# A change to a kernel

A Trainium2 kernel in raw Bass. Each change is traced through the code before it is run; then its result is given, and at the end why.

## The kernel

This version passes the check below. Parts that the changes do not touch are left out, as marked.

~~~python
from contextlib import ExitStack
import numpy as np
import concourse.bass as bass
from concourse import mybir
P = 128
F32 = mybir.dt.float32
F32R = mybir.dt.float32r
BF16 = mybir.dt.bfloat16
U32 = mybir.dt.uint32
I32 = mybir.dt.int32
ALU = mybir.AluOpType
ACT = mybir.ActivationFunctionType
AX = mybir.AxisListType
MIX = 0.6
EPS = 1e-5
def build(nc, x, ctx, g_xattn, g_ffn, mix_w, mix_b, wg, W, bias, out):
    B, S, H = x.shape
    D = ctx.shape[2]
    E = W.shape[0]
    N = B * S
    T = N // P
    K = H // P
    DC = D // P
    TB = S // P
    RING = 4
    assert (K, TB, DC) == (8, 8, 2) and T % RING == 0
    SLOTS = (N + E * (P - 1)) // P + 1
    assert SLOTS % RING == 0
    TAB = SLOTS + RING
    HALF = 512
    KH = K // 2
    G = 2 * K
    WP = 4
    NOBODY = 2 * N
    META = 4
    CG = 4
    NCG = T // CG
# ... lines 38 to 40 left out
    x1_rows = nc.dram_tensor("x1_rows", [N, H], F32, kind="Internal").ap()
    x1_t = x1_rows.rearrange("(b p c) h -> b c p h", b=B, c=TB)
    tok_rows = nc.dram_tensor("tok_rows", [N, META], F32, kind="Internal").ap()
    def tile_of(rows, t):
        return rows[bass.ds(t // TB, 1), bass.ds(t % TB, 1)].rearrange("b c p h -> (b c p) h")
    def group_of(rows, g):
        return rows[bass.ds(g // 2, 1), bass.ds(g % 2, 1)].rearrange("b a p h -> (b a p) h")
    w_blocks = W.rearrange("e (j p) h -> e j p h", p=P)
    st = ExitStack()
    with st:
        def sb(name, shape, dt=F32, where=st):
            return where.enter_context(nc.sbuf_tensor(name, shape, dt))
        def sem(name):
            return st.enter_context(nc.semaphore(name))
        ident = sb("ident", [P, P])
        w_raw = sb("w_raw", [P, K, H])
        bias_bc = sb("bias_bc", [P, 2, H])
        meta_gat = sb("meta_gat", [P, RING, META])
        slot_row = sb("slot_row", [P, TAB], U32)
        gather_row = sb("gather_row", [P, RING], U32)
        scatter_row = sb("scatter_row", [P, RING], U32)
        n_filled = sb("n_filled", [1, 1], I32)
        slot_tab = sb("slot_tab", [1, 2, TAB], I32)
        zone1 = ExitStack()
        with zone1:
            x_in = sb("x_in", [P, RING, H], F32, zone1)
            ctx_in = sb("ctx_in", [P, 2, CG * D], F32, zone1)
            ctx_tr = sb("ctx_tr", [P, CG, DC, P], F32, zone1)
            x1_tr = sb("x1_tr", [P, K, P], F32, zone1)
            zone1_end = nc.sbuf_base
        x_gat = sb("x_gat", [P, RING, H])
        xn = sb("xn", [P, H])
        xt_hi = sb("xt_hi", [P, K, P], F32R)
        xt_lo = sb("xt_lo", [P, K, P], F32R)
        res = sb("res", [P, 2, H])
        assert zone1_end <= nc.sbuf_base
        zone2 = ExitStack()
        with zone2:
            sb("even_weights", [P, 2, K, H], F32, zone2)
            tiles_zone = ExitStack()
            with tiles_zone:
                x1 = sb("x1", [P, RING, H], F32, tiles_zone)
                sig = sb("sig", [P, 2, H], F32, tiles_zone)
                sj = sb("sj", [P, 2, P, TB], F32, tiles_zone)
                tiles_end = nc.sbuf_base
            lane_hot = sb("lane_hot", [P, T, P], F32, zone2)
            slot_hot = sb("slot_hot", [P, T, TAB], F32, zone2)
            slot_val = sb("slot_val", [P, T, TAB], F32, zone2)
            sb("gap", [P, (tiles_end - nc.sbuf_base) // 4], F32, zone2)
            def sa(name, shape, dt=F32):
                return sb(name, shape, dt, zone2)
            ones = sa("ones", [P, P])
            ones_bf = sa("ones_bf", [P, P], BF16)
            rank_f = sa("rank_f", [P, P])
            rank_w = sa("rank_w", [P, P], BF16)
            wcol = sa("wcol", [P, 2 * DC])
            wj_bc = sa("wj_bc", [P, DC, P])
            gates = sa("gates", [P, 3])
            th = sa("th", [P, 2])
            c_sig = sa("c_sig", [P, 1])
            c_ln = sa("c_ln", [P, 1])
            half_b = sa("half_b", [P, 1])
            minus_half = sa("minus_half", [P, T])
            wg_sb = sa("wg_sb", [P, K, E])
            wg_mean = sa("wg_mean", [P, E])
            wg_c = sa("wg_c", [P, K, E])
            ln_raw = sa("ln_raw", [P, RING, 2, 6])
            ln_mv = sa("ln_mv", [P, RING, 2])
            ln_rs = sa("ln_rs", [P, RING, 4])
            ln_b = sa("ln_b", [P, RING])
            x1_raw = sa("x1_raw", [P, RING, 2, 6])
            si = sa("si", [P, T])
            mv_ring = sa("mv_ring", [P, RING, 2])
            x1_mv = sa("x1_mv", [P, T, 2])
            iota_lane = sa("iota_lane", [P, P])
            iota_slot = sa("iota_slot", [P, TAB])
            iota_full = sa("iota_full", [P, T])
            iota_pick = sa("iota_pick", [P, E])
            pick = sa("pick", [P, E, T])
            onehot = sa("onehot", [P, E, T], BF16)
            scaled = sa("scaled", [P, E, T])
            upto = sa("upto", [P, E, T])
            place = sa("place", [P, E, T])
            seg = sa("seg", [P, E, T])
            full = sa("full", [P, E, T])
            top = sa("top", [P, T])
            top_pick = sa("top_pick", [P, T])
            esum = sa("esum", [P, T])
            rstd = sa("rstd", [P, T])
            pos = sa("pos", [P, T], I32)
            slot = sa("slot", [P, T], I32)
            lane = sa("lane", [P, T], I32)
            row = sa("row", [P, T])
            tok = sa("tok", [P, T, META])
            n_slots = sa("n_slots", [P, E])
            slot_end = sa("slot_end", [P, E])
            slot_start = sa("slot_start", [P, E])
            first_slot = sa("first_slot", [1, E])
            cmp_a = sa("cmp_a", [1, TAB, E])
            cmp_b = sa("cmp_b", [1, TAB, E])
            tab_f = sa("tab_f", [1, 3, TAB])
            zone2_end = nc.sbuf_base
        wt = sb("wt", [P, 2, 2, K, H], F32R)
        assert zone2_end <= nc.sbuf_base
        bank = [st.enter_context(nc.psum_tensor(f"bank{i}", [P, HALF], F32)) for i in range(8)]
        out_ps = bank[0:2]
        xt_ps = bank[2:4]
        w_ps = bank[4:8]
        ctx_ps, sj_ps, si_ps, mean_ps, lg_ps = bank[0:2], bank[4], bank[5], bank[6], bank[7]
        rank_ps, total_ps = bank[0][:, 0:E * T], bank[0][:, E * T:2 * E * T]
        row_ps = bank[1]
        x_landed = [sem(f"x_landed{r}") for r in range(RING)]
        ctx_landed = [sem(f"ctx_landed{r}") for r in range(2)]
        x1_stored = [sem(f"x1_stored{r}") for r in range(RING)]
        w_landed = [sem(f"w_landed{j}") for j in range(K)]
        row_landed = [sem(f"row_landed{r}") for r in range(RING)]
        row_stored = [sem(f"row_stored{r}") for r in range(2)]
        meta_landed = [sem(f"meta_landed{r}") for r in range(RING)]
        gates_landed = sem("gates_landed")
        wcol_landed = sem("wcol_landed")
        wg_landed = sem("wg_landed")
        bias_landed = sem("bias_landed")
        tok_stored = sem("tok_stored")
        pool_step = sem("pool_step")
        dve_step = sem("dve_step")
        pool_passed = sem("pool_passed")
        dve_passed = sem("dve_passed")
        masks_ready = sem("masks_ready")
        tanh_ready = sem("tanh_ready")
        scales_ready = sem("scales_ready")
        wj_ready = sem("wj_ready")
        mean_ready = sem("mean_ready")
        wgc_ready = sem("wgc_ready")
        ctx_turned = sem("ctx_turned")
        ctx_copied = sem("ctx_copied")
        sj_summed = sem("sj_summed")
        sj_ready = sem("sj_ready")
        sig_ready = sem("sig_ready")
        raw_ready = sem("raw_ready")
        mv_ready = sem("mv_ready")
        lin_ready = sem("lin_ready")
        x1_ready = sem("x1_ready")
        raw1_ready = sem("raw1_ready")
        mv1_ready = sem("mv1_ready")
        mv_kept = sem("mv_kept")
        x1_turned = sem("x1_turned")
        x1_copied = sem("x1_copied")
        logits_ready = sem("logits_ready")
        iotas_ready = sem("iotas_ready")
        onehot_ready = sem("onehot_ready")
        less_max = sem("less_max")
        rstd_ready = sem("rstd_ready")
        scaled_ready = sem("scaled_ready")
        exp_ready = sem("exp_ready")
        gate_ready = sem("gate_ready")
        ranks_ready = sem("ranks_ready")
        slots_ready = sem("slots_ready")
        hot_ready = sem("hot_ready")
        rows_summed = sem("rows_summed")
        rows_ready = sem("rows_ready")
        slots_told = sem("slots_told")
        w_turned = sem("w_turned")
        w_hi_ready = sem("w_hi_ready")
        w_lo_ready = sem("w_lo_ready")
        xn_ready = sem("xn_ready")
        xt_turned = [sem(f"xt_turned{g}") for g in range(2)]
# ... lines 207 to 213 left out
        LAST = T // RING - 1
        CTX_LOOPS = NCG - 2
        Q = T // 4
        W0_FIRST, W0_SECOND = 2, 4
        @block.sync
        def _(sp):
# ... lines 220 to 223 left out
            sp.dma_start(gates[:, 2:3], mix_b.unsqueeze(0).to_broadcast([P, 1])).then_inc(gates_landed, 16)
            with nc.allow_non_contiguous_dma(reason="512 weights, once, as columns"):
                sp.dma_start(wcol[:, :], mix_w.rearrange("a (c p) -> p (a c)", p=P)).then_inc(wcol_landed, 16)
            for r in range(RING):
# ... lines 228 to 230 left out
            sp.dma_start(ctx_in[:, 0, :], group_of(ctx_t, 2)).then_inc(ctx_landed[0], 16)
            def tiles(i, ctx_par=None, more_x=True):
                for r in range(RING):
                    t = RING * i + r
                    sp.wait_ge(x1_ready, t + 1)
                    if more_x:
                        sp.dma_start(x_in[:, r, :], tile_of(x_t, t + RING)).then_inc(x_landed[r], 16)
                    sp.dma_start(tile_of(x1_t, t), x1[:, r, :]).then_inc(x1_stored[r], 16)
                    if r == 0 and ctx_par is not None:
                        sp.wait_ge(ctx_turned, i + 2)
                        sp.dma_start(ctx_in[:, ctx_par, :], group_of(ctx_t, i + 3)).then_inc(ctx_landed[ctx_par], 16)
                    if isinstance(i, int) and i >= LAST - 1:
                        j = RING * (i - LAST + 1) + r
                        sp.dma_start(w_raw[:, j, :], w_blocks[0, j]).then_inc(w_landed[j], 16)
# ... lines 245 to 255 left out
            def load_weights(e):
                for j in range(K):
                    sp.wait_ge(w_turned, G * (e - 1) + 2 * j + 2)
                    sp.dma_start(w_raw[:, j, :], w_blocks[e, j]).then_inc(w_landed[j], 16)
            def load_bias(e):
                sp.wait_ge(w_lo_ready, G * e + 1)
                sp.dma_start(bias_bc[:, bass.ds(e % 2, 1), :].rearrange("p a h -> p (a h)"),
                             bias[bass.ds(e, 1), :].to_broadcast([P, H])).then_inc(bias_landed, 16)
            load_weights(1)
            with sp.Fori(1, E - 1) as e:
# ... lines 266 to 269 left out
        def _(pool):
            steps = [0]
            def link(ins):
                steps[0] += 1
                ins.then_inc(pool_step, 1)
                pool.wait_ge(pool_step, steps[0])
# ... lines 276 to 282 left out
            link(nc.gpsimd.affine_select(out=rank_f[:, :], in_=ones[:, :], compare_op=ALU.is_gt, fill=0.0,
                                         base=0, pattern=[[1, P]], channel_multiplier=-1))
            nc.gpsimd.tensor_scalar(rank_w[:, :], rank_f[:, :], -1.0, None, ALU.add).then_inc(masks_ready, 1)
            pool.wait_ge(scales_ready, 1)
            def settled(done, value):
                pool.wait_ge(done, value)
                pool.sem_inc(pool_passed, 1)
            def linear(t, r):
                first = steps[0] + 5 * t
                settled(mv_ready, t + 1)
                nc.gpsimd.tensor_scalar(ln_rs[:, r, 0:1], ln_mv[:, r, 1:2], EPS, None, ALU.add).then_inc(pool_step, 1)
                settled(pool_step, first + 1)
                nc.gpsimd.tensor_tensor(ln_rs[:, r, 1:2], ln_rs[:, r, 0:1], minus_half[:, 0:1],
# ... lines 296 to 299 left out
                settled(pool_step, first + 3)
                nc.gpsimd.tensor_scalar(ln_rs[:, r, 3:4], ln_rs[:, r, 2:3], 1.0, None, ALU.add).then_inc(pool_step, 1)
                nc.gpsimd.tensor_scalar(ln_b[:, r:r + 1], ln_mv[:, r, 0:1], ln_rs[:, r, 2:3], -1.0,
                                        ALU.mult, ALU.mult).then_inc(pool_step, 1)
# ... lines 304 to 314 left out
            nc.gpsimd.iota(row[:, :].rearrange("p (b c) -> p b c", c=TB), [[S, B], [1, TB]], base=-NOBODY,
                           channel_multiplier=TB, allow_small_or_imprecise_dtypes=True).then_inc(iotas_ready, 1)
            with pool.Fori(0, T // RING) as i:
                for r in range(RING):
# ... lines 319 to 324 left out
            link(nc.gpsimd.tensor_tensor(tok[:, :, 2], x1_mv[:, :, 0], rstd[:, :], ALU.mult))
            nc.gpsimd.tensor_scalar(tok[:, :, 2], tok[:, :, 2], -1.0, None, ALU.mult).then_inc(rstd_ready, 1)
            pool.wait_ge(less_max, 1)
            nc.gpsimd.tensor_tensor(scaled[:, :, :], scaled[:, :, :], rstd[:, :].unsqueeze(1).to_broadcast([P, E, T]),
# ... lines 329 to 337 left out
            def gather(t, r, nth):
                nc.gpsimd.tensor_copy(gather_row[:, r:r + 1], slot_row[:, bass.ds(t, 1)]).then_inc(pool_step, 1)
                settled(pool_step, base + nth + 1)
                nc.gpsimd.indirect_dma_start(
                    out=x_gat[:, r, :], out_offset=None, in_=x1_rows,
                    in_offset=bass.IndirectOffsetOnAxis(ap=gather_row[:, r:r + 1], axis=0),
                    bounds_check=N - 1, oob_is_err=False).then_inc(row_landed[r], 16)
                nc.gpsimd.indirect_dma_start(
                    out=meta_gat[:, r, :], out_offset=None, in_=tok_rows,
                    in_offset=bass.IndirectOffsetOnAxis(ap=gather_row[:, r:r + 1], axis=0),
                    bounds_check=N - 1, oob_is_err=False).then_inc(meta_landed[r], 16)
            def scatter(t, r, nth):
                nc.gpsimd.tensor_copy(scatter_row[:, r:r + 1], slot_row[:, bass.ds(t, 1)]).then_inc(pool_step, 1)
                settled(pool_step, base + nth + 1)
                nc.gpsimd.indirect_dma_start(
                    out=out_rows, out_offset=bass.IndirectOffsetOnAxis(ap=scatter_row[:, r:r + 1], axis=0),
                    in_=res[:, r % 2, :], in_offset=None,
                    bounds_check=N - 1, oob_is_err=False).then_inc(row_stored[r % 2], 16)
            AHEAD = RING - 1
            for r in range(AHEAD):
                gather(r, r, r)
            pool.wait_ge(slots_told, 1)
            with pool.Fori(0, SLOTS // RING) as i:
                for r in range(RING):
                    t = RING * i + r
                    kind = pool.value_load(slot_tab[0:1, 0, bass.ds(t, 1)], min_val=0, max_val=2)
                    with pool.If(kind > 0):
                        settled(res_ready[1], t)
                        gather(t + AHEAD, (r + AHEAD) % RING, AHEAD + 2 * t)
                        pool.wait_ge(res_ready[0], t + 1)
                        settled(res_ready[1], t + 1)
                        scatter(t, r, AHEAD + 2 * t + 1)
                    with pool.Else():
                        pool.nop()
            filled = pool.value_load(n_filled[0:1, 0:1], min_val=E, max_val=SLOTS - 1)
# ... lines 373 to 375 left out
        def _(act):
            act.wait_ge(gates_landed, 48)
            nc.scalar.activation(th[:, :], gates[:, 0:2], ACT.Tanh).then_inc(tanh_ready, 1)
            def ctx_copy(g):
                act.wait_ge(ctx_turned, g + 1)
                for b in range(2):
                    last = nc.scalar.activation(
                        ctx_tr[:, 2 * b:2 * b + 2, :, :].rearrange("p c d n -> p (c d n)"), ctx_ps[b][:, :], ACT.Copy)
                last.then_inc(ctx_copied, 1)
            def sj_copy(g):
                act.wait_ge(sj_summed, g + 1)
                nc.scalar.activation(
                    sj[:, bass.ds((g // 2) % 2, 1), :, bass.ds(CG * (g % 2), CG)].rearrange("p a n c -> p c (a n)"),
                    sj_ps[:, :].rearrange("p (c n) -> p c n", c=CG), ACT.Identity, bias=half_b[:, 0:1])
                nc.scalar.activation(si[:, bass.ds(CG * g, CG)], si_ps[:, 0:CG], ACT.Identity,
                                     bias=half_b[:, 0:1]).then_inc(sj_ready, 1)
            def sigmoid(t, r):
                act.wait_ge(sj_ready, 2 * (t // TB) + 2)
                nc.scalar.activation(
                    sig[:, r % 2, :], sj[:, bass.ds((t // TB) % 2, 1), :, :].rearrange("p a n c -> p (a n c)"),
                    ACT.Sigmoid, bias=si[:, bass.ds(t, 1)]).then_inc(sig_ready, 1)
            act.wait_ge(scales_ready, 1)
            for g in range(2):
                ctx_copy(g)
                sj_copy(g)
            sigmoid(0, 0)
            def tiles(i, more_ctx, last=False):
                for r in range(RING):
                    t = RING * i + r
                    if more_ctx and r == 0:
                        ctx_copy(i + 2)
                    if not (last and r == RING - 1):
                        act.wait_ge(x1_ready, t)
                        sigmoid(t + 1, (r + 1) % RING)
                    if more_ctx and r == 1:
                        sj_copy(i + 2)
                    for g in range(2):
                        act.wait_ge(x1_turned, 2 * t + g + 1)
                        nc.scalar.activation(x1_tr[:, KH * g:KH * (g + 1), :].rearrange("p k n -> p (k n)"),
                                             xt_ps[g][:, :], ACT.Copy).then_inc(x1_copied, 1)
            with act.Fori(0, CTX_LOOPS) as i:
                tiles(i, True)
            for i in range(CTX_LOOPS, LAST):
                tiles(i, False)
            tiles(LAST, False, last=True)
            def cut_high(e, g, par):
                act.wait_ge(w_turned, G * e + g + 1)
                j, kh = g // 2, g % 2
                nc.scalar.activation(
                    wt[:, bass.ds(par, 1), 0, KH * kh:KH * (kh + 1), P * j:P * (j + 1)]
                    .rearrange("p a k o -> p (a k) o"),
                    w_ps[g % WP][:, :].rearrange("p (k o) -> p k o", k=KH), ACT.Copy).then_inc(w_hi_ready, 1)
            def normalise(t, r):
                act.wait_ge(row_landed[r], 16 * ((t - r) // RING + 1))
                act.wait_ge(meta_landed[r], 16 * ((t - r) // RING + 1))
                nc.scalar.activation(xn[:, :], x_gat[:, r, :], ACT.Identity,
                                     bias=meta_gat[:, r, 2:3], scale=meta_gat[:, r, 1:2]).then_inc(xn_ready, 1)
            def xt_high(t, g, first=False):
                act.wait_ge(xt_turned[g], t + 1)
                if not first:
                    act.wait_ge(xt_used if g == 0 else sum_ready[1], t)
                nc.scalar.activation(xt_hi[:, KH * g:KH * (g + 1), :].rearrange("p k n -> p (k n)"),
                                     xt_ps[g][:, :], ACT.Copy).then_inc(xt_hi_ready[g], 1)
            for g in range(WP):
                cut_high(0, g, 0)
            act.wait_ge(scaled_ready, 1)
            nc.scalar.activation(scaled[:, :, :], scaled[:, :, :], ACT.Exp).then_inc(exp_ready, 1)
            for g in range(WP, 12):
# ... lines 444 to 447 left out
            for g in range(2):
                xt_high(0, g, first=True)
            act.wait_ge(slots_told, 1)
            with act.Fori(0, SLOTS // RING) as i:
                for r in range(RING):
                    t = RING * i + r
                    kind = act.value_load(slot_tab[0:1, 0, bass.ds(t, 1)], min_val=0, max_val=2)
                    with act.If(kind > 1):
                        e = act.value_load(slot_tab[0:1, 1, bass.ds(t, 1)], min_val=0, max_val=E - 1)
                        par = act.snap((e + 1) % 2)
                        normalise(t + 1, (r + 1) % RING)
                        for g in range(12):
                            cut_high(e + 1, g, par)
                        xt_high(t + 1, 0)
                        for g in range(12, G):
                            cut_high(e + 1, g, par)
                        xt_high(t + 1, 1)
                    with act.Else():
                        with act.If(kind > 0):
                            normalise(t + 1, (r + 1) % RING)
# ... lines 468 to 473 left out
        def _(dve):
            steps = [0]
            def link(ins):
                steps[0] += 1
                ins.then_inc(dve_step, 1)
                dve.wait_ge(dve_step, steps[0])
            dve.wait_ge(tanh_ready, 1)
            nc.vector.tensor_scalar(c_sig[:, :], th[:, 0:1], MIX, None, ALU.mult)
            nc.vector.tensor_scalar(c_ln[:, :], th[:, 0:1], 1.0 - MIX, None, ALU.mult)
            nc.vector.tensor_scalar(half_b[:, :], gates[:, 2:3], 0.5, None, ALU.mult).then_inc(scales_ready, 1)
            dve.wait_ge(wcol_landed, 16)
            for c in range(DC):
                last = nc.vector.tensor_copy(wj_bc[:, c, :], wcol[:, DC + c:DC + c + 1].to_broadcast([P, P]))
            last.then_inc(wj_ready, 1)
            dve.wait_ge(mean_ready, 1)
            link(nc.vector.tensor_reduce(wg_mean[:, :], mean_ps[:, 0:K * E].rearrange("p (k e) -> p e k", k=K),
# ... lines 490 to 494 left out
            def settled(done, value):
                dve.wait_ge(done, value)
                dve.sem_inc(dve_passed, 1)
            def stats(t, r):
                dve.wait_ge(x_landed[r], 16 * ((t - r) // RING + 1))
                nc.vector.bn_stats(ln_raw[:, r, 0, :], x_in[:, r, 0:HALF])
                nc.vector.bn_stats(ln_raw[:, r, 1, :], x_in[:, r, HALF:H]).then_inc(raw_ready, 1)
            def moments(t, r):
                settled(raw_ready, t + 1)
                nc.vector.bn_aggr(ln_mv[:, r, :], ln_raw[:, r, :, :].rearrange("p a b -> p (a b)")).then_inc(mv_ready, 1)
            def tiles(i, last=False):
                for r in range(RING):
                    t = RING * i + r
                    ahead = not (last and r >= RING - 2)
                    dve.wait_ge(sig_ready, t + 1)
                    dve.wait_ge(lin_ready, t + 1)
                    dve.wait_ge(x1_stored[r], 16 * ((t - r) // RING))
                    nc.vector.scalar_tensor_tensor(out=x1[:, r, :], in0=sig[:, r % 2, :], scalar=c_sig[:, 0:1],
                                                   in1=x_in[:, r, :], op0=ALU.mult, op1=ALU.add).then_inc(x1_ready, 1)
                    if ahead:
                        stats(t + 2, (r + 2) % RING)
                    dve.wait_ge(x1_ready, t + 1)
                    nc.vector.bn_stats(x1_raw[:, r, 0, :], x1[:, r, 0:HALF])
                    nc.vector.bn_stats(x1_raw[:, r, 1, :], x1[:, r, HALF:H]).then_inc(raw1_ready, 1)
                    if ahead:
                        moments(t + 2, (r + 2) % RING)
                    settled(raw1_ready, t + 1)
                    nc.vector.bn_aggr(mv_ring[:, r, :],
                                      x1_raw[:, r, :, :].rearrange("p a b -> p (a b)")).then_inc(mv1_ready, 1)
                dve.wait_ge(mv1_ready, RING * i + RING)
                nc.vector.tensor_copy(x1_mv[:, bass.ds(RING * i, RING), :], mv_ring[:, :, :]).then_inc(mv_kept, 1)
            for t in range(2):
                stats(t, t)
                moments(t, t)
            with dve.Fori(0, LAST) as i:
                tiles(i)
            tiles(LAST, last=True)
            def cut_low(e, g, par):
                dve.wait_ge(w_hi_ready, G * e + g + 1)
                j, kh = g // 2, g % 2
                where = wt[:, bass.ds(par, 1), :, KH * kh:KH * (kh + 1), P * j:P * (j + 1)]
                nc.vector.tensor_tensor(where[:, :, 1].rearrange("p a k o -> p (a k) o"),
                                        w_ps[g % WP][:, :].rearrange("p (k o) -> p k o", k=KH),
                                        where[:, :, 0].rearrange("p a k o -> p (a k) o").bitcast(F32),
                                        ALU.subtract).then_inc(w_lo_ready, 1)
            def mark(ins):
                steps[0] += 1
                ins.then_inc(dve_step, 1)
                return steps[0]
            def after(step):
                dve.wait_ge(dve_step, step)
            def by_token(ap):
                return ap.rearrange("p e t -> p t e")
            def per_token(ap):
                return ap.unsqueeze(1).to_broadcast([P, E, T])
            products = lg_ps[:, 0:E * T].rearrange("p (e t) -> p e t", e=E)
            link(nc.vector.memset(seg[:, :, :], 1.0))
            link(nc.vector.memset(seg[:, :, 0:1], 0.0))
            dve.wait_ge(logits_ready, T)
            link(nc.vector.reduce_max(top[:, :], by_token(products), AX.X))
            link(nc.vector.tensor_tensor(pick[:, :, :], products, per_token(top[:, :]), ALU.is_equal))
            dve.wait_ge(iotas_ready, 1)
            link(nc.vector.tensor_tensor(pick[:, :, :], pick[:, :, :],
                                         iota_pick[:, :].unsqueeze(2).to_broadcast([P, E, T]), ALU.mult))
            link(nc.vector.reduce_max(top_pick[:, :], by_token(pick[:, :, :]), AX.X))
            nc.vector.tensor_tensor(onehot[:, :, :], pick[:, :, :], per_token(top_pick[:, :]),
                                    ALU.is_equal).then_inc(onehot_ready, 1)
            nc.vector.tensor_tensor(scaled[:, :, :], products, per_token(top[:, :]), ALU.subtract).then_inc(less_max, 1)
            for g in range(W0_FIRST):
                cut_low(0, g, 0)
            dve.wait_ge(ranks_ready, 1)
            link(nc.vector.tensor_tensor_scan(upto[:, :, :].rearrange("p e t -> p (e t)"),
                                              seg[:, :, :].rearrange("p e t -> p (e t)"),
                                              total_ps, 0.0, ALU.mult, ALU.add))
            counted = mark(nc.vector.tensor_tensor(full[:, :, :], upto[:, :, T - 1:T].to_broadcast([P, E, T]),
                                                   iota_full[:, :].unsqueeze(1).to_broadcast([P, E, T]), ALU.is_gt))
            placed = mark(nc.vector.tensor_tensor(place[:, :, :], upto[:, :, :],
# ... lines 572 to 580 left out
            link(nc.vector.tensor_tensor(place[:, :, :], place[:, :, :], onehot[:, :, :], ALU.mult))
            with nc.allow_low_precision("whole numbers below 2**13"):
                link(nc.vector.reduce_sum(pos[:, :], by_token(place[:, :, :]), AX.X))
            for r in range(RING):
                dve.wait_ge(x1_stored[r], 16 * (T // RING))
            link(nc.vector.tensor_scalar(slot[:, :], pos[:, :], 7, None, ALU.arith_shift_right))
            nc.vector.tensor_scalar(lane[:, :], pos[:, :], P - 1, None, ALU.bitwise_and).then_inc(slots_ready, 1)
            dve.wait_ge(exp_ready, 1)
            link(nc.vector.reduce_sum(esum[:, :], by_token(scaled[:, :, :]), AX.X))
            link(nc.vector.reciprocal(esum[:, :], esum[:, :]))
            dve.wait_ge(rstd_ready, 1)
            nc.vector.tensor_scalar(tok[:, :, 0], esum[:, :], th[:, 1:2], None, ALU.mult).then_inc(gate_ready, 1)
            link(nc.vector.tensor_tensor(slot_hot[:, :, :], iota_slot[:, :].unsqueeze(1).to_broadcast([P, T, TAB]),
                                         slot[:, :].unsqueeze(2).to_broadcast([P, T, TAB]), ALU.is_equal))
# ... lines 595 to 619 left out
            link(nc.vector.reduce_sum(tab_f[:, 0, :], cmp_a[:, :, :], AX.X))
            nc.vector.tensor_scalar(slot_tab[:, 1, :], tab_f[:, 0, :], -1.0, None, ALU.add).then_inc(slots_told, 1)
            def xt_low(t, g):
                dve.wait_ge(xt_hi_ready[g], t + 1)
                nc.vector.tensor_tensor(xt_lo[:, KH * g:KH * (g + 1), :].rearrange("p k n -> p (k n)"),
                                        xt_ps[g][:, :],
                                        xt_hi[:, KH * g:KH * (g + 1), :].rearrange("p k n -> p (k n)").bitcast(F32),
                                        ALU.subtract).then_inc(xt_ready[g], 1)
            def finish(i, r, t, h, par):
                cols = slice(HALF * h, HALF * (h + 1))
                if h == 0:
                    dve.wait_ge(row_stored[r % 2], 32 * i + 16 * (r // 2))
                dve.wait_ge(sum_ready[h], t + 1)
                nc.vector.tensor_tensor(res[:, r % 2, cols], out_ps[h][:, :],
                                        bias_bc[:, bass.ds(par, 1), cols].rearrange("p a o -> p (a o)"),
                                        ALU.add).then_inc(biased, 1)
                dve.wait_ge(biased, 2 * t + h + 1)
                nc.vector.scalar_tensor_tensor(out=res[:, r % 2, cols], in0=res[:, r % 2, cols],
                                               scalar=meta_gat[:, r, 0:1], in1=x_gat[:, r, cols],
                                               op0=ALU.mult, op1=ALU.add).then_inc(res_ready[h], 1)
            for g in range(W0_SECOND, G):
                cut_low(0, g, 0)
            for g in range(2):
                xt_low(0, g)
            with dve.Fori(0, SLOTS // RING) as i:
                for r in range(RING):
                    t = RING * i + r
                    kind = dve.value_load(slot_tab[0:1, 0, bass.ds(t, 1)], min_val=0, max_val=2)
                    e = dve.value_load(slot_tab[0:1, 1, bass.ds(t, 1)], min_val=0, max_val=E - 1)
                    par = dve.snap(e % 2)
                    with dve.If(kind > 1):
                        nxt = dve.snap((e + 1) % 2)
                        dve.wait_ge(bias_landed, 16 * e + 16)
                        for g in range(8):
                            cut_low(e + 1, g, nxt)
                        finish(i, r, t, 0, par)
                        for g in range(8, 12):
                            cut_low(e + 1, g, nxt)
# ... lines 658 to 660 left out
                        xt_low(t + 1, 1)
                        finish(i, r, t, 1, par)
                    with dve.Else():
                        with dve.If(kind > 0):
                            dve.wait_ge(bias_landed, 16 * e + 16)
                            finish(i, r, t, 0, par)
                            for g in range(2):
                                xt_low(t + 1, g)
                            finish(i, r, t, 1, par)
                        with dve.Else():
                            dve.nop()
                        dve.nop()
        @block.tensor
        def _(pe):
            pe.wait_ge(masks_ready, 1)
            pe.wait_ge(wg_landed, 16)
            nc.tensor.matmul(mean_ps[:, 0:K * E], ones[:, :], wg_sb[:, :, :].rearrange("p k e -> p (k e)"),
                             start=True, stop=True).then_inc(mean_ready, 1)
            pe.wait_ge(wj_ready, 1)
            def turn_context(g, par):
                pe.wait_ge(ctx_landed[par], 16 * ((g - par) // 2 + 1))
                for c in range(CG):
                    for d in range(DC):
                        last = nc.tensor.transpose(ctx_ps[c // 2][:, P * (2 * (c % 2) + d):P * (2 * (c % 2) + d + 1)],
                                                   ctx_in[:, par, D * c + P * d:D * c + P * (d + 1)], ident[:, :])
                last.then_inc(ctx_turned, 1)
            def sum_context(g):
                pe.wait_ge(ctx_copied, g + 1)
                for d in range(DC):
                    nc.tensor.matmul(sj_ps[:, :].rearrange("p (c n) -> p c n", c=CG), wj_bc[:, d, :],
                                     ctx_tr[:, :, d, :], start=(d == 0), stop=(d == DC - 1))
                for c in range(CG):
                    for d in range(DC):
                        last = nc.tensor.matmul(si_ps[:, c:c + 1], ctx_tr[:, c, d, :], wcol[:, d:d + 1],
                                                start=(d == 0), stop=(d == DC - 1))
                last.then_inc(sj_summed, 1)
            for g in range(2):
                turn_context(g, g)
                pe.wait_ge(sj_ready, g)
                sum_context(g)
            pe.wait_ge(wgc_ready, 1)
            def tiles(i, ctx_par=None):
                for r in range(RING):
                    t = RING * i + r
                    if ctx_par is not None and r == 0:
                        turn_context(i + 2, ctx_par)
                    if ctx_par is not None and r == 1:
                        pe.wait_ge(sj_ready, i + 2)
                        sum_context(i + 2)
                    pe.wait_ge(x1_ready, t + 1)
                    for g in range(2):
                        for k in range(KH):
                            last = nc.tensor.transpose(xt_ps[g][:, P * k:P * (k + 1)],
                                                       x1[:, r, P * (KH * g + k):P * (KH * g + k + 1)], ident[:, :])
                        last.then_inc(x1_turned, 1)
                    pe.wait_ge(x1_copied, 2 * t + 2)
                    for k in range(K):
                        last = nc.tensor.matmul(
                            lg_ps[:, 0:E * T].rearrange("p (e t) -> p e t", e=E)[:, :, bass.ds(t, 1)]
                            .rearrange("p e a -> p (e a)"),
                            x1_tr[:, k, :], wg_c[:, k, :], start=(k == 0), stop=(k == K - 1))
                    last.then_inc(logits_ready, 1)
            with pe.Fori(0, CTX_LOOPS // 2) as ii:
                tiles(2 * ii, 0)
                tiles(2 * ii + 1, 1)
            for i in range(CTX_LOOPS, LAST + 1):
                tiles(i)
            def weight_group(e, g):
                j, kh = g // 2, g % 2
                if kh == 0:
                    pe.wait_ge(w_landed[j], 16 * e + 16)
                for k in range(KH):
                    c = KH * kh + k
                    last = nc.tensor.transpose(w_ps[g % WP][:, P * k:P * (k + 1)], w_raw[:, j, P * c:P * (c + 1)],
                                               ident[:, :])
                last.then_inc(w_turned, 1)
            def weight_groups(low, high):
                for g in range(low, high):
                    if g >= WP:
                        pe.wait_ge(w_lo_ready, g - WP + 1)
                    weight_group(0, g)
            pe.wait_ge(sj_ready, NCG)
            weight_groups(0, WP - 1)
            pe.wait_ge(onehot_ready, 1)
            hot = onehot[:, :, :].rearrange("p e t -> p (e t)")
            nc.tensor.matmul(rank_ps, rank_w[:, :], hot, start=True, stop=True)
            nc.tensor.matmul(total_ps, ones_bf[:, :], hot, start=True, stop=True).then_inc(ranks_ready, 1)
            pe.wait_ge(less_max, 1)
            weight_groups(WP - 1, WP + W0_FIRST)
            for q in range(4):
                pe.wait_ge(hot_ready, q + 1)
                for t in range(Q * q, Q * (q + 1)):
                    last = nc.tensor.matmul(row_ps[:, 0:TAB], lane_hot[:, t, :], slot_val[:, t, :],
                                            start=(t == 0), stop=(t == T - 1))
            last.then_inc(rows_summed, 1)
            weight_groups(WP + W0_FIRST, G)
            def turn(t):
                pe.wait_ge(xn_ready, t + 1)
                for g in range(2):
                    for k in range(KH):
                        last = nc.tensor.transpose(xt_ps[g][:, P * k:P * (k + 1)],
                                                   xn[:, P * (KH * g + k):P * (KH * g + k + 1)], ident[:, :])
                    last.then_inc(xt_turned[g], 1)
            def multiply(t, e, par, prepare):
                pe.wait_ge(w_lo_ready, G * e + G)
                for h in range(2):
# ... lines 767 to 769 left out
                    for k in range(K):
                        if h == 0 and k % KH == 0:
                            pe.wait_ge(xt_ready[k // KH], t + 1)
                        for n, (xs, part) in enumerate(((xt_hi, 0), (xt_hi, 1), (xt_lo, 0))):
                            last = nc.tensor.matmul(
                                out_ps[h][:, :], xs[:, k, :],
                                wt[:, bass.ds(par, 1), part, k, HALF * h:HALF * (h + 1)]
                                .rearrange("p a o -> p (a o)"),
                                start=(k == 0 and n == 0), stop=(k == K - 1 and n == 2))
                        if k == K - 1:
                            last.then_inc(sum_ready[h], 1)
                        if h == 1 and k == KH - 1:
                            last.then_inc(xt_used, 1)
                        if prepare:
                            g = K * h + k
# ... lines 785 to 800 left out
def kernel(**inputs):
# ... lines 802 to 806 left out
    for name in names:
        a = np.ascontiguousarray(inputs[name])
        arrays[f"in_{name}"] = a
        args.append(nc.dram_tensor(f"in_{name}", a.shape, mybir.dt.from_np(a.dtype), kind="ExternalInput").ap())
    shape = inputs["x"].shape
    args.append(nc.dram_tensor("out_x", shape, F32, kind="ExternalOutput").ap())
# ... lines 813 to 816 left out
~~~

## The check

Each version is built for the chip and then run in the instruction-level simulator with its race detector on. The run must end, and the outputs must be finite and agree with the reference within bounds. A version can fail by a data race, a semaphore race, a deadlock, NaN or inf, wrong values, a read of memory that it has not written, or a refusal by the build. The simulator fills memory that was never written with NaN and refuses most reads of bytes that still belong to an earlier tile.

## Change 1, to the kernel above

~~~diff
--- before.py
+++ after.py
@@ -66,7 +66,7 @@
             x_in = sb("x_in", [P, RING, H], F32, zone1)
             ctx_in = sb("ctx_in", [P, 2, CG * D], F32, zone1)
             ctx_tr = sb("ctx_tr", [P, CG, DC, P], F32, zone1)
-            x1_tr = sb("x1_tr", [P, K, P], F32, zone1)
+            x1_tr = sb("x1_tr", [P, 2, K, P], F32, zone1)
             zone1_end = nc.sbuf_base
         x_gat = sb("x_gat", [P, RING, H])
         xn = sb("xn", [P, H])
@@ -110,6 +110,7 @@
             ln_b = sa("ln_b", [P, RING])
             x1_raw = sa("x1_raw", [P, RING, 2, 6])
             si = sa("si", [P, T])
+            lgt = sa("lgt", [E, 2, RING, P])
             mv_ring = sa("mv_ring", [P, RING, 2])
             x1_mv = sa("x1_mv", [P, T, 2])
             iota_lane = sa("iota_lane", [P, P])
@@ -146,7 +147,7 @@
         out_ps = bank[0:2]
         xt_ps = bank[2:4]
         w_ps = bank[4:8]
-        ctx_ps, sj_ps, si_ps, mean_ps, lg_ps = bank[0:2], bank[4], bank[5], bank[6], bank[7]
+        ctx_ps, sj_ps, lgt_ps, si_ps, mean_ps, lg_ps = bank[0:2], bank[4], bank[5], bank[6], bank[5], bank[7]
         rank_ps, total_ps = bank[0][:, 0:E * T], bank[0][:, E * T:2 * E * T]
         row_ps = bank[1]
         x_landed = [sem(f"x_landed{r}") for r in range(RING)]
@@ -185,6 +186,8 @@
         mv_kept = sem("mv_kept")
         x1_turned = sem("x1_turned")
         x1_copied = sem("x1_copied")
+        lgt_summed = sem("lgt_summed")
+        lgt_copied = sem("lgt_copied")
         logits_ready = sem("logits_ready")
         iotas_ready = sem("iotas_ready")
         onehot_ready = sem("onehot_ready")
@@ -399,25 +402,33 @@
                 ctx_copy(g)
                 sj_copy(g)
             sigmoid(0, 0)
-            def tiles(i, more_ctx, last=False):
+            def lgt_copy(i):
+                act.wait_ge(lgt_summed, RING * i + RING)
+                nc.scalar.activation(lgt[:, bass.ds(i % 2, 1), :, :].rearrange("e a t n -> e (a t n)"),
+                                     lgt_ps[0:E, :], ACT.Copy).then_inc(lgt_copied, 1)
+            def tiles(i, more_ctx, first=False, last=False):
                 for r in range(RING):
                     t = RING * i + r
-                    if more_ctx and r == 0:
-                        ctx_copy(i + 2)
                     if not (last and r == RING - 1):
                         act.wait_ge(x1_ready, t)
                         sigmoid(t + 1, (r + 1) % RING)
+                    if r == 0 and not first:
+                        lgt_copy(i - 1)
                     if more_ctx and r == 1:
+                        ctx_copy(i + 2)
+                    if more_ctx and r == 3:
                         sj_copy(i + 2)
                     for g in range(2):
                         act.wait_ge(x1_turned, 2 * t + g + 1)
-                        nc.scalar.activation(x1_tr[:, KH * g:KH * (g + 1), :].rearrange("p k n -> p (k n)"),
+                        nc.scalar.activation(x1_tr[:, r % 2, KH * g:KH * (g + 1), :].rearrange("p k n -> p (k n)"),
                                              xt_ps[g][:, :], ACT.Copy).then_inc(x1_copied, 1)
-            with act.Fori(0, CTX_LOOPS) as i:
+            tiles(0, True, first=True)
+            with act.Fori(1, CTX_LOOPS) as i:
                 tiles(i, True)
             for i in range(CTX_LOOPS, LAST):
                 tiles(i, False)
             tiles(LAST, False, last=True)
+            lgt_copy(LAST)
             def cut_high(e, g, par):
                 act.wait_ge(w_turned, G * e + g + 1)
                 j, kh = g // 2, g % 2
@@ -550,7 +561,7 @@
             products = lg_ps[:, 0:E * T].rearrange("p (e t) -> p e t", e=E)
             link(nc.vector.memset(seg[:, :, :], 1.0))
             link(nc.vector.memset(seg[:, :, 0:1], 0.0))
-            dve.wait_ge(logits_ready, T)
+            dve.wait_ge(logits_ready, T // RING)
             link(nc.vector.reduce_max(top[:, :], by_token(products), AX.X))
             link(nc.vector.tensor_tensor(pick[:, :, :], products, per_token(top[:, :]), ALU.is_equal))
             dve.wait_ge(iotas_ready, 1)
@@ -684,11 +695,12 @@
                         last = nc.tensor.transpose(ctx_ps[c // 2][:, P * (2 * (c % 2) + d):P * (2 * (c % 2) + d + 1)],
                                                    ctx_in[:, par, D * c + P * d:D * c + P * (d + 1)], ident[:, :])
                 last.then_inc(ctx_turned, 1)
-            def sum_context(g):
+            def sum_sj(g):
                 pe.wait_ge(ctx_copied, g + 1)
                 for d in range(DC):
                     nc.tensor.matmul(sj_ps[:, :].rearrange("p (c n) -> p c n", c=CG), wj_bc[:, d, :],
                                      ctx_tr[:, :, d, :], start=(d == 0), stop=(d == DC - 1))
+            def sum_si(g):
                 for c in range(CG):
                     for d in range(DC):
                         last = nc.tensor.matmul(si_ps[:, c:c + 1], ctx_tr[:, c, d, :], wcol[:, d:d + 1],
@@ -697,34 +709,51 @@
             for g in range(2):
                 turn_context(g, g)
                 pe.wait_ge(sj_ready, g)
-                sum_context(g)
+                sum_sj(g)
+                sum_si(g)
             pe.wait_ge(wgc_ready, 1)
-            def tiles(i, ctx_par=None):
+            def router_by_token(i, par):
+                pe.wait_ge(lgt_copied, i + 1)
+                for r in range(RING):
+                    last = nc.tensor.matmul(
+                        lg_ps[:, 0:E * T].rearrange("p (e t) -> p e t", e=E)[:, :, bass.ds(RING * i + r, 1)]
+                        .rearrange("p e a -> p (e a)"),
+                        lgt[:, par, r, :], ident[0:E, 0:E], start=True, stop=True)
+                last.then_inc(logits_ready, 1)
+            def tiles(i, par, more_ctx=True, first=False):
                 for r in range(RING):
                     t = RING * i + r
-                    if ctx_par is not None and r == 0:
-                        turn_context(i + 2, ctx_par)
-                    if ctx_par is not None and r == 1:
-                        pe.wait_ge(sj_ready, i + 2)
-                        sum_context(i + 2)
                     pe.wait_ge(x1_ready, t + 1)
                     for g in range(2):
                         for k in range(KH):
                             last = nc.tensor.transpose(xt_ps[g][:, P * k:P * (k + 1)],
                                                        x1[:, r, P * (KH * g + k):P * (KH * g + k + 1)], ident[:, :])
                         last.then_inc(x1_turned, 1)
+                    if more_ctx:
+                        if r == 0:
+                            turn_context(i + 2, par)
+                        if r == 1:
+                            pe.wait_ge(sj_ready, i + 2)
+                            sum_sj(i + 2)
+                        if r == 2:
+                            sum_si(i + 2)
+                    if r == 3 and not first:
+                        router_by_token(i - 1, 1 - par)
+                    if r == 0 and not first:
+                        pe.wait_ge(lgt_copied, i)
                     pe.wait_ge(x1_copied, 2 * t + 2)
                     for k in range(K):
-                        last = nc.tensor.matmul(
-                            lg_ps[:, 0:E * T].rearrange("p (e t) -> p e t", e=E)[:, :, bass.ds(t, 1)]
-                            .rearrange("p e a -> p (e a)"),
-                            x1_tr[:, k, :], wg_c[:, k, :], start=(k == 0), stop=(k == K - 1))
-                    last.then_inc(logits_ready, 1)
-            with pe.Fori(0, CTX_LOOPS // 2) as ii:
+                        last = nc.tensor.matmul(lgt_ps[0:E, P * r:P * (r + 1)], wg_c[:, k, :], x1_tr[:, r % 2, k, :],
+                                                start=(k == 0), stop=(k == K - 1))
+                    last.then_inc(lgt_summed, 1)
+            tiles(0, 0, first=True)
+            tiles(1, 1)
+            with pe.Fori(1, CTX_LOOPS // 2) as ii:
                 tiles(2 * ii, 0)
                 tiles(2 * ii + 1, 1)
             for i in range(CTX_LOOPS, LAST + 1):
-                tiles(i)
+                tiles(i, i % 2, more_ctx=False)
+            router_by_token(LAST, LAST % 2)
             def weight_group(e, g):
                 j, kh = g // 2, g % 2
                 if kh == 0:
@@ -740,6 +769,7 @@
                         pe.wait_ge(w_lo_ready, g - WP + 1)
                     weight_group(0, g)
             pe.wait_ge(sj_ready, NCG)
+            pe.wait_ge(lgt_copied, T // RING)
             weight_groups(0, WP - 1)
             pe.wait_ge(onehot_ready, 1)
             hot = onehot[:, :, :].rearrange("p e t -> p (e t)")
~~~

### Trace

1. The diff, hunk by hunk.
 - `x1_tr` becomes `[P, 2, K, P]` in zone1.
 - `lgt` `[E, 2, RING, P]` is new in zone2.
 - PSUM names move: `lgt_ps` and `mean_ps` take bank 5, `si_ps` takes bank 6; `sj_ps` keeps bank 4 and `lg_ps` bank 7.
 - Semaphores `lgt_summed` and `lgt_copied` are new.
 - ScalarE: `lgt_copy` is added, `ctx_copy` moves from r=0 to r=1 and behind `sigmoid`, `sj_copy` moves from r=1 to r=3, tile group 0 is peeled, and there is a trailing `lgt_copy(LAST)`.
 - VectorE waits for `logits_ready` at `T // RING` instead of `T`.
 - TensorE: `sum_context` is split into `sum_sj` (r=1) and `sum_si` (r=2). `turn_context` follows the x1 transposes. Logits are formed transposed in `lgt_ps`, then turned by `router_by_token` at r=3. Groups 0 and 1 are peeled.
 - Before the weights there is a wait `lgt_copied >= T // RING`.

2. Space in zone1, per partition. `x_in` 16384 + `ctx_in` 8192 + `ctx_tr` 4096 + `x1_tr` 8192 = 36864. The overlay is `x_gat` 16384 + `xn` 4096 + `xt_hi` 4096 + `xt_lo` 4096 + `res` 8192 = 36864. So `assert zone1_end <= nc.sbuf_base` holds with equality. The second half of `x1_tr` now lies under the second half of `res`, whose first writer is `finish`, after `sum_ready`, which comes long after the logits are read.

3. Space in zone2. `lgt` adds 2·4·128·4 = 4096 bytes. `2*E*T` columns must fit in a 512-column bank, so `E*T` is at most 256, and the small buffers sum to about 21 KB. `wt` gives 131072 bytes against 65536 + 32768 before those buffers, leaving about 12 KB of slack. It fits.

4. Banks. Does `mean_ps` in bank 5 meet `lgt_ps`? The VectorE reads of `mean_ps` precede the release that TensorE awaits with `pe.wait_ge(wgc_ready, 1)` before any tile; the lines after that reduction are left out in part. `si_ps` on bank 6 is written only by `sum_si`. In its prologue use, the mean sits in bank 5 and is untouched. Four groups share bank 5 in `lgt_ps`, one per r, each finished before the next starts. The Trainium skill's PSUM page says that a `first_mm` clears bits, not data, so finished columns survive.

5. Operands. `lgt_ps[0:E, P*r:...]` is [E, 128] from stationary `wg_c[:, k, :]` [128, E] and moving `x1_tr[:, r % 2, k, :]` [128, 128]: legal. `router_by_token` uses stationary `lgt[:, par, r, :]` [E, 128] and moving `ident[0:E, 0:E]`, giving [128, E]: legal, and it is a turn of the logits. `lgt_copy` writes [E, 512] from [E, 512].

6. Reuse of `lgt_ps` and `lgt`. At r=0 of group i, TensorE has `pe.wait_ge(lgt_copied, i)`, so the copy of group i-1 is finished before bank 5 is overwritten. `lgt_copy(i)` writes parity i%2, last read by `router_by_token(i-2)` at r=3 of group i-1. It waits for `lgt_summed >= 4i+4`, issued later on TensorE, where the skill's TensorE page says MATMULs complete in program order. Ordered.

7. `x1_tr` reuse. ScalarE writes parity r%2 for tile t after `x1_turned >= 2t+1`. Those transposes stand behind the matmuls of t-1 and t-2 on TensorE. Ordered by the same statement.

8. Counts. `logits_ready` is raised by `router_by_token` for i-1 in groups 1..LAST, then for LAST: `LAST + 1 = T // RING`. `lgt_copied` reaches the same total. `lgt_summed` is raised once per tile, so `RING * i + RING` is right.

9. Moved waits on ScalarE. Does `sj_copy` at r=3 still come before every wait on `sj_ready` on that same queue? `sigmoid(t, r)` opens with `act.wait_ge(sj_ready, 2 * (t // TB) + 2)`, and only `sj_copy` carries `.then_inc(sj_ready, 1)`, on ScalarE itself. TB is 8 and RING is 4.
 - Prologue: `sj_copy(0)`, `sj_copy(1)` give `sj_ready` = 2. `sigmoid(0, 0)` needs 2: passes.
 - Group 0 (peeled), r=0..2: `sigmoid(1..3)` need 2: pass. r=3, t=3: `sigmoid(4, 0)` needs 2·(4//8)+2 = 2, passes; then `sj_copy(2)` gives 3.
 - Group 1, first trip of `act.Fori(1, CTX_LOOPS)`: r=0..2 run `sigmoid(5..7)`, needing 2: pass. r=3, t=7: the body's first act is `sigmoid(t + 1, ...)` = `sigmoid(8, 0)`, needing 2·(8//8)+2 = 4. The value is 3.
 - The fourth increment is `sj_copy(3)`, from `if more_ctx and r == 3: sj_copy(i + 2)` with i=1. It is printed after the `sigmoid` call in the same body, so it lies behind the blocked wait on the same in-order queue.

10. Could something else raise `sj_ready` or skip the sigmoid? The skip condition is `last and r == RING - 1`, and `last` is False here. No other printed increment of `sj_ready` exists. In the earlier version `sj_copy(i + 2)` stood at r=1, so `sj_copy(3)` was done two tiles before `sigmoid(8)`; the move to r=3 puts it behind. The trip exists for any legal size, since TensorE itself peels groups 0 and 1 with context.

11. Does the rest of the chip reach that point and then stop? TensorE at tile 7: `x1_ready >= 8` is met, the transposes run, `router_by_token(0, 0)` needs `lgt_copied >= 1`, met at r=0 of group 1. It then needs `x1_copied >= 16`, which ScalarE would give after the blocked `sigmoid`. VectorE waits for `sig_ready >= 9` on tile 8. SyncE waits for `x1_ready >= 9`. GpSimd can run a tile or so ahead in `linear`, whose lines are partly left out, but it cannot raise `sj_ready`. All queues stall.

12. Remaining places, briefly. `ctx_copy(i + 2)` at r=1 on ScalarE waits for `ctx_turned >= i + 3`, given at r=0 by TensorE: met. `sum_sj` at r=1 waits for that copy, which precedes ScalarE's x1 copies of r=1: met. The weight groups take banks 4 to 6 after `sj_ready >= NCG` and `lgt_copied >= T // RING`: ordered, had the run got there.

13. Weighing. Space, operand legality, bank reuse and counts close. The one fault is ScalarE waiting at tile 7 for `sj_ready` = 4, whose last increment it issues itself afterwards. It holds on every schedule and stands before any output. The forecast is a hang.

Verdict before the run: it deadlocks (chance of passing: 3 in 100).

### Result

The version deadlocked.

~~~text
DeadlockException: Deadlock detected!
simulate(): machine quiescent with 37 timeline(s) still parked — deadlock:
  Core 0: ACT waits for an instruction of its own.
  The program has branches, so an instruction said to be still to come may never run.
  Core 0: ACT is stuck at I-5792 (FusedRegOps, just before kernel.py:397): sj_ready (Sem146) is 3 and must be >= 4. ACT I-1186 (Activation, kernel.py:393) would add 1, but comes 6 instructions after this wait, on the same engine.
  Core 0: SP is stuck at I-5726 (FusedRegOps, just befor
~~~

## Trying a fix

Step 9 found it: ACT is stuck with `sj_ready` at 3, needing 4, in `sigmoid(8, 0)`; the Activation named, 6 instructions later, is `sj_copy(3)`'s. The message is cut at SP. Moving the copy to r=2 puts it before that wait and follows `sum_si`.

~~~diff
--- before.py
+++ after.py
@@ -417,5 +417,5 @@
                     if more_ctx and r == 1:
                         ctx_copy(i + 2)
-                    if more_ctx and r == 3:
+                    if more_ctx and r == 2:
                         sj_copy(i + 2)
                     for g in range(2):
~~~

Before `sigmoid(8b)`, the prologue and groups 0 to 2b-1 give 2b+2 increments, exactly the count awaited. At r=2 TensorE issues `sum_si` before waiting for that tile's `x1_copied`, so `sj_copy` closes no new cycle. Bank 4 and bank 6 reuse stays behind `sj_ready >= i + 2`. Space is unchanged. The remaining risk is a left-out wait or a second fault in the later routing that the hang hid. Chance of passing: 85 in 100.

The patched version passed the check.

The pass confirms that `sj_copy` at r=2 removes the deadlock and the check found no second fault behind it in the simulator; the patched version was not run on a chip. The patch cures the order and adds no wait. It gives up one tile of the delay that the change gave `sj_copy`: ScalarE now waits for `sum_si` in the tile that issues it. The buffers, banks and router order stay.

## Why change 1 failed

The deciding rule comes from the code and the message: an in-order queue cannot pass a wait when the increment still missing comes only from its own later instructions. The Trainium skill's PSUM page calls ScalarE's queue strict FIFO, so a chip would hang as well (not run). Before the change, `sj_copy` at r=1 protected these lines: it stood two tiles ahead of the call that needs its increment.

The trace in hindsight. The forecast before the first run was right, and steps 9 and 10 decided it: they hold against the code and the message. Step 3's "about 21 KB" is an estimate, as `E` and `T` are not printed. Step 4's order of the `mean_ps` reads and step 11's remark on `linear` rested partly on left-out lines. The result shows that the build found space. The patched version, which keeps the buffers, banks and router order, passed in the simulator; that settles the space, bank and count doubts there, not on a chip.

To carry over. When a call that raises a semaphore is moved later within a loop body on an in-order engine, check every wait on that semaphore on the same engine by real counts, above all at the trip where a floor division such as `t // TB` steps up.
